# A change to a kernel

A Trainium2 kernel in raw Bass. Each change is traced through the code before it is run; then its result is given, and at the end why.

## The inputs

From the reference program:

~~~python
kernel_name = 'mk_recurrent_d2_jaxref_r4_da5a5f'
~~~

The reference program's inputs, by name, type and shape:

~~~text
L0_attn_x: float32 [8, 512, 256]
L0_attn_Wq: float32 [256, 1024]
L0_attn_Wk: float32 [256, 1024]
L0_attn_Wv: float32 [256, 1024]
L0_attn_Wo: float32 [1024, 256]
L0_attn_bo: float32 [256]
L0_ffn_w_gate: int32 [768, 256]
L0_ffn_w_up: int32 [768, 256]
L0_ffn_w_down: int32 [256, 768]
L1_attn_wq: float32 [256, 256]
L1_attn_bq: float32 [256]
L1_attn_wk: float32 [256, 256]
L1_attn_bk_: float32 [256]
L1_attn_wv: float32 [256, 256]
L1_attn_bv: float32 [256]
L1_attn_wo: float32 [256, 256]
L1_attn_bo: float32 [256]
L1_ffn_w1: float32 [8, 256, 704]
L1_ffn_w3: float32 [8, 256, 704]
L1_ffn_w2: float32 [8, 704, 256]
~~~

## The kernel

This version passes the check below. Parts that the changes do not touch are left out, as marked.

~~~python
from contextlib import ExitStack
import numpy as np
import concourse.bass as bass
from concourse import mybir
from concourse.alu_op_type import AluOpType as ALU
ACT = mybir.ActivationFunctionType
AXX = mybir.AxisListType.X
F32 = mybir.dt.float32
F32R = mybir.dt.float32r
BF16 = mybir.dt.bfloat16
I32 = mybir.dt.int32
P = 128
B, T, C = 8, 512, 256
NT = T // P
NC = C // P
EPS = 1e-5
H0, D0 = 16, 64
NP0 = H0 // 2
PC0 = 6 * D0
F0 = 768
NF0 = F0 // P
# ... lines 22 to 27 stand in the diff
FR1 = F1 - (NF1 - 1) * P
FM1 = (NF1 - 1) * P
S3 = 3 * D1
CE = T // E1
SOFF = [0, 128, 384, 768]
PTOFF = [0, 512, 1024, 896]
NEG = -1.0e30
def rope_tables():
    inv = (np.float32(1.0) / np.float32(10000.0) ** (np.arange(0, D0, 2, dtype=np.float32) / np.float32(D0))).astype(np.float32)
    ang = (np.arange(T, dtype=np.float32)[:, None] * inv[None, :]).astype(np.float32).astype(np.float64)
    t = np.stack([np.cos(ang), -np.sin(ang), np.sin(ang)], 1).astype(np.float32)
    return np.ascontiguousarray(t.reshape(NT, P, 3, D0 // 2).transpose(1, 0, 2, 3))
class Names:
    pass
class Mem:
    def __init__(self, nc, ctx):
        self.nc, self.ctx = nc, ctx
    def sb(self, name, shape, dt=F32):
        return self.ctx.enter_context(self.nc.sbuf_tensor(name, shape, dt))
    def ps(self, name, shape, dt=F32):
        return self.ctx.enter_context(self.nc.psum_tensor(name, shape, dt))
    def sem(self, name):
        return self.ctx.enter_context(self.nc.semaphore(name))
# ... lines 51 to 68 left out
def load_layer0(nc, m, c, io):
# ... lines 70 to 82 left out
    with ExitStack() as ctx:
# ... lines 84 to 107 left out
        with nc.Block() as block:
# ... lines 109 to 121 left out
            def _(act):
                for i in range(NC):
# ... lines 124 to 127 left out
                    act.copy(o[:, :, 2 * D0:], v[:, :, 2 * D0:]).then_inc(hi_done, 1)
                act.wait_ge(wg_in, 16)
                act.copy(flat(c.wg), wg_int[:]).then_inc(int_cast, 1)
                act.wait_ge(wu_in, 16)
                act.copy(flat(c.wu), wu_int[:]).then_inc(int_cast, 1)
# ... lines 133 to 136 left out
                act.copy(flat(c.wd), wd_int[:]).then_inc(int_cast, 1)
# ... lines 138 to 163 left out
def layer0(nc, m, c, io):
    with ExitStack() as ctx:
# ... lines 166 to 194 left out
        sc = t.ps("sc", [P, 3, 512])
        po = t.ps("po", [P, 512])
        w = t.ps("w", [P, 4, 512])
# ... lines 198 to 213 left out
        gate_up_done = t.sem("gate_up_done")
# ... lines 215 to 247 left out
        HALF = (slice(0, D0), slice(D0, 2 * D0))
# ... lines 249 to 252 left out
        with nc.Block() as block:
# ... lines 254 to 290 left out
            def _(pe):
# ... lines 292 to 296 left out
                def gate_up(b):
                    for f in range(NF0):
                        for j, wt in enumerate((c.wg, c.wu)):
# ... lines 300 to 308 left out
                            for k in range(NC):
                                for q, xt in enumerate((xt_hi, xt_lo)):
                                    mm = pe.matmul(w[:, bank, :], wt[:, k, f * P:(f + 1) * P], xt[:, k, :],
                                                   start=(k == 0 and q == 0), stop=(k == NC - 1 and q == 1))
                            mm.then_inc(gate_up_done, 1)
                def down(b):
                    for i in range(NT):
                        pe.wait_ge(rope_mult, NT * (NP0 * b + 1) + i + 1)
                        for f in range(NF0):
# ... lines 318 to 320 left out
                            for q, hh in enumerate((ho_hi, ho_lo)):
# ... lines 322 to 496 left out
            def _(act):
# ... lines 498 to 503 left out
                def turn_x(b):
                    for k in range(NC):
                        act.wait_ge(xn_turned, NC * b + k + 1)
                        act.copy(xt_hi[:, k, :], w[:, SLOT[k], :]).then_inc(xt_hi_done, 1)
                def take_v(n, hp, i, bank):
                    act.wait_ge(proj_done, NT * n + i + 1)
                    act.copy(v_ring[:, hp % 4 * NT + i, :], w[:, bank, 4 * D0:PC0]).then_inc(v_done, 1)
                def take_qk(n, h, banks=w):
                    own, other = HALF[h], HALF[1 - h]
                    act.wait_ge(qk_turned, 2 * n + 2)
                    act.copy(qs[own, h, :], banks[own, 1, :]).then_inc(stack_hi, 1)
                    act.wait_ge(qk_turned, 2 * n + 3)
                    act.copy(k1[own, h, :], banks[own, 2, :]).then_inc(stack_hi, 1)
                def take_o(n, hp):
                    act.wait_ge(av_done, n + 2)
                    act.copy(ho_hi[:, bass.ds(hp, 1), :].rearrange("p o t -> p (o t)"), po[:, :]).then_inc(o_hi_done, 1)
                def take_p(n, first):
                    for turn, (src, at, width) in enumerate(((po if first else w[:, 3], 1024, 256), (w[:, 1], 0, 512), (w[:, 2], 512, 512))):
                        act.wait_ge(p_turned, 6 * n + turn + 1)
                        act.copy(pt[:, 0, at:at + width], src[:, 0:width]).then_inc(pt_a_copied, 1)
# ... lines 524 to 545 left out
                def round_wo(part):
                    act.wait_ge(wo_in, 16 * part + 16)
                    half = slice(part * NP0 // 2, (part + 1) * NP0 // 2)
                    act.copy(c.wo_hi[:, half], wo_raw[:]).then_inc(wo_hi_done, 1)
                def row(b, last=False):
                    n = b * NP0
                    for f in range(NF0 + 1):
                        if f < NF0:
                            act.wait_ge(gate_up_done, 2 * NF0 * b + 2 * f + 1)
# ... lines 555 to 557 left out
                        if f > 0:
                            act.wait_ge(hid_done, NF0 * b + f)
                            act.copy(ho_hi[:, f - 1, :], hid[:, (f - 1) % 2, :]).then_inc(hid_hi_done, 1)
# ... lines 561 to 570 left out
                    for i in range(NT):
                        act.wait_ge(down_done, NT * b + i + 1)
                        act.copy(gate[:, i, :], w[:, FOUR[i], 0:C]).then_inc(g_done, 1)
# ... lines 574 to 585 left out
                act.copy(nmax[:, 0, 0:1], c.ident[:, 0:1]).then_inc(exp_done, 4)
# ... lines 587 to 592 left out
            def _(dve):
# ... lines 594 to 612 left out
                def take_p(n):
                    for j, (at, width) in enumerate(((0, 512), (512, 512), (1024, 256))):
# ... lines 615 to 673 left out
                def rest_wo(part):
                    half = slice(part * NP0 // 2, (part + 1) * NP0 // 2)
# ... lines 676 to 680 left out
                def row(b, first=False, last=False):
                    n = b * NP0
                    for f in range(NF0 + 1):
                        if f < NF0:
                            dve.wait_ge(silu_done, NF0 * b + f + 1)
                            dve.wait_ge(gate_up_done, 2 * NF0 * b + 2 * f + 2)
# ... lines 687 to 788 left out
                for b in range(B):
                    row(b, last=b == B - 1)
def project_z(pe, c, n, s, out, xs):
    cols = slice(s * C + n % 2 * P, s * C + n % 2 * P + P)
    for k in range(NC):
        pe.matmul(out, c.w1h0[:, k, cols], xs[0][:, k, :], start=(k == 0), stop=False)
        pe.matmul(out, c.w1h0[:, k, cols], xs[1][:, k, :], start=False, stop=False)
        mm = pe.matmul(out, c.w1l0[:, k, cols], xs[0][:, k, :], start=False, stop=(k == NC - 1))
    mm.then_inc(c.z_done, 1)
def round_z(act, c, n, s, src):
    act.wait_ge(c.z_done, 2 * n + s + 1)
    if n > 0:
        act.wait_ge(c.z_stored, 96 * n)
    act.activation(c.zt[:, 0, s, :], src, ACT.Identity, bias=c.bz[:, 2 * s + n % 2:2 * s + n % 2 + 1], scale=1.0).then_inc(c.zt_hi_done, 1)
def rest_z(dve, c, n, s, src):
    dve.wait_ge(c.zt_hi_done, 2 * n + s + 1)
    dve.scalar_tensor_tensor(out=c.zt[:, 1, s, :], in0=src, scalar=c.bz[:, 2 * s + n % 2:2 * s + n % 2 + 1],
                             in1=c.zt[:, 0, s, :].bitcast(F32), op0=ALU.add, op1=ALU.subtract).then_inc(c.zt_lo_done, 1)
def store_z(sp, c, io, n):
    for s, parts in enumerate(((0, 1, 0), (0, 0, 1))):
        sp.wait_ge(c.zt_hi_done, 2 * n + s + 1)
# ... lines 810 to 822 stand in the diff
        sg, hid = sg_hid[:, 0], sg_hid[:, 1]
        SPLIT = 3
        rows = [h[:].bitcast(F32).rearrange("p f t -> p (f t)")[:, r * NT * C:(r + 1) * NT * C] for h in (hh, hl) for r in range(3)]
        rows += [sg_hid[:, r].rearrange("p s t -> p (s t)") for r in range(2)]
        xa = [r.rearrange("p (t c) -> p t c", c=C) for r in rows]
        xn = c.zt[:].bitcast(F32).rearrange("p l w n -> p (l w n)").rearrange("p (r t n) -> p r t n", r=2, t=NT)
        aggr = t.sb("aggr1", [P, B * NT, 2])
        dev = t.sb("dev1", [P, B * NT])
        rstd = t.sb("rstd1", [P, B * NT])
        shift = t.sb("shift1", [P, B * NT])
        eps = t.sb("eps1", [P, 1])
        go = t.sb("go", [P, NT, C])
        w = t.ps("wx", [P, 4, 512])
        dn = t.ps("dn", [P, 4, 512])
        x_in = [t.sem(f"x1_in{b}") for b in range(B)]
        eps_set = t.sem("eps_set1")
        aggr_done = t.sem("aggr_done1")
        dev_done = t.sem("dev_done1")
        rstd_done = t.sem("rstd_done1")
        xn_act = t.sem("xn_act1")
        xn_dve = t.sem("xn_dve1")
# ... lines 844 to 853 left out
        gate_up_done = t.sem("gate_up_done1")
# ... lines 855 to 868 left out
        GU1 = 2 * NF1 - 1
        def rows_of(f):
            return slice(FR1, P) if f == NF1 - 1 else slice(0, P)
        def store(queue, e, i):
            queue.wait_ge(g_done, NT * e + i + 1)
            dst = io.gate1.rearrange("b (e k) c -> e b k c", e=E1)[bass.ds(e, 1), 2 * i:2 * i + 2]
            queue.dma_start(dst.rearrange("o b k c -> (o b) k c"), go[:, i, :]).then_inc(g_stored, 16)
        with nc.Block() as block:
            @block.sync
            def _(sp):
                def load13(e):
# ... lines 880 to 885 left out
                    sp.dma_start(r1[:, :, F1:FP1], w3[:, :, FM1:F1]).then_inc(w13_in, 16)
                    sp.dma_start(r3[:], w3[:, :, 0:FM1]).then_inc(w13_in, 16)
                def load2(e):
# ... lines 889 to 892 left out
                    sp.dma_start(r2[:, 0:NF1 - 1, :], io.w2[one, 0:FM1].rearrange("o (f p) n -> p (o f) n", p=P)).then_inc(w2_in, 16)
                    for h in range(2):
                        sp.dma_start(r2[h * FR1:(h + 1) * FR1, NF1 - 1:NF1, :], io.w2[one, FM1:F1].rearrange("o p n -> p o n")).then_inc(w2_in, 16)
# ... lines 896 to 901 left out
                        load13(0)
                load2(0)
                load(1)
                sp.dma_start(c.bz[:], io.bz1).then_inc(a_bias_in, 16)
                sp.dma_start(c.bv1[:], io.bv1.partition_broadcast(P)).then_inc(a_bias_in, 16)
                sp.dma_start(c.bo1[:], io.bo1.partition_broadcast(P)).then_inc(a_bias_in, 16)
                sp.wait_ge(xt_hi_done, NC * B)
                sp.dma_start(io.xt1_hi, c.xt1_hi[:].bitcast(F32)).then_inc(xt_stored, 16)
                sp.wait_ge(xt_lo_done, NC * B)
                sp.dma_start(io.xt1_lo, c.xt1_lo[:].bitcast(F32)).then_inc(xt_stored, 16)
                for e in range(E1 - 2):
                    load(e + 2)
                    for i in range(NT):
                        store(sp, e, i)
                sp.wait_ge(hi13, 2 * E1)
                sp.wait_ge(lo13, 2 * E1)
                sp.dma_start(r1[:], io.wqkv1.rearrange("(c p) n -> p c n", p=P)).then_inc(a_w_in, 16)
                sp.wait_ge(hi2, E1)
                sp.wait_ge(lo2, E1)
                sp.dma_start(r2[:, 0:NC, :], io.wo1.rearrange("(c p) n -> p c n", p=P)).then_inc(a_w_in, 16)
# ... lines 922 to 931 stand in the diff
                        pool.affine_select(out=c.sel[2 * S3:P, e, :], in_=c.sel[2 * S3:P, e, :], compare_op=ALU.not_equal, fill=1.0,
                                           base=-(row + e), pattern=[[0, T]], channel_multiplier=1).then_inc(sel_set, 1)
                    pool.wait_ge(sel_set, 3 + row)
                for e in range(E1):
                    for f in range(NF1 - 1):
                        pool.wait_ge(hid_hi_done, NF1 * e + f + 1)
                        pool.tensor_tensor(hl[:, f, :], hid[:, f % 2, :], hh[:, f, :].bitcast(F32),
                                           ALU.subtract).then_inc(hid_lo_done, 1)
            @block.scalar
            def _(act):
                def split(e, u, part):
                    if part == 0:
                        act.wait_ge(down_done, NT * (e - 1))
                    if part < 2:
                        act.wait_ge(w13_in, 48 * e + 48)
                        act.copy((w1h, w3h)[part][u][:], (r1, r3)[part][:]).then_inc(hi13, 1)
                    else:
                        act.wait_ge(w2_in, 48 * e + 48)
                        act.copy(w2h[u][:], r2[:]).then_inc(hi2, 1)
                def split_attention(part):
                    if part == 0:
                        act.wait_ge(down_done, NT * (E1 - 1))
                        act.wait_ge(a_w_in, 32)
                        act.mul(c.w1h0[:, :, 0:C], r1[:, :, 0:C], 0.25).then_inc(a_hi_done, 1)
                    elif part == 1:
                        act.copy(c.w1h0[:, :, C:], r1[:, :, C:]).then_inc(a_hi_done, 1)
                    else:
                        act.copy(c.w2h0[:, 0:NC, :], r2[:, 0:NC, :]).then_inc(a_hi_done, 1)
                def ffn(e, u, last=False):
                    for f in range(NF1 + 1):
                        if f < NF1:
                            act.wait_ge(gate_up_done, GU1 * e + 2 * f + 1)
                            if f > 1:
                                act.wait_ge(hid_done, NF1 * e + f - 1)
                            src = slice(0, FR1) if f == NF1 - 1 else slice(0, P)
                            act.activation(sg[rows_of(f), f % 2, :], w[src, 2 * f % 4, :], ACT.Silu).then_inc(silu_done, 1)
                        if f > 0:
                            act.wait_ge(hid_done, NF1 * e + f)
                            part = rows_of(f - 1)
                            act.copy(hh[part, f - 1, :], hid[part, (f - 1) % 2, :]).then_inc(hid_hi_done, 1)
# ... lines 972 to 987 left out
                def turned_hi(b):
                    for k in range(NC):
                        act.wait_ge(xn_turned, NC * b + k + 1)
                        act.copy(c.xt1_hi[:, k, b * T:(b + 1) * T], dn[:, b % 2 * NC + k, :]).then_inc(xt_hi_done, 1)
# ... lines 992 to 995 left out
                for b in range(B):
# ... lines 997 to 1005 left out
                    if b == SPLIT:
                        act.wait_ge(w13_in, 48)
                        act.copy(w1h[0][:], r1[:]).then_inc(hi13, 1)
                        act.copy(w3h[0][:], r3[:]).then_inc(hi13, 1)
                turned_hi(B - 1)
                act.wait_ge(w2_in, 48)
                act.copy(w2h[0][:], r2[:]).then_inc(hi2, 1)
                for e in range(E1):
                    ffn(e, e % 2, last=e == E1 - 1)
            @block.vector
            def _(dve):
                def split(e, u, part):
                    if part < 2:
                        dve.wait_ge(hi13, 2 * e + part + 1)
                        hi, lo, raw = ((w1h, w1l, r1), (w3h, w3l, r3))[part]
# ... lines 1021 to 1024 left out
                def split_attention(part):
# ... lines 1026 to 1033 left out
                    else:
                        dve.tensor_tensor(c.w2l0[:, 0:NC, :], r2[:, 0:NC, :], c.w2h0[:, 0:NC, :].bitcast(F32), ALU.subtract).then_inc(a_lo_done, 1)
                def ffn(e, u, last=False):
                    for f in range(NF1):
                        dve.wait_ge(silu_done, NF1 * e + f + 1)
                        dve.wait_ge(gate_up_done, GU1 * e + min(2 * f + 2, GU1))
# ... lines 1040 to 1062 left out
                def turned_lo(b):
                    for k in range(NC):
                        dve.wait_ge(xt_hi_done, NC * b + k + 1)
                        at = slice(b * T, (b + 1) * T)
# ... lines 1067 to 1083 left out
                for e in range(E1):
                    ffn(e, e % 2, last=e == E1 - 1)
# ... lines 1086 to 1088 left out
            def _(pe):
                def tokens(xt, k, e):
                    return xt[:, k, :].rearrange("p (b e k) -> p b e k", b=B, e=E1)[:, :, bass.ds(e, 1), :].rearrange("p b o k -> p b (o k)")
                def ffn(e, u, last=False):
                    pe.wait_ge(hi13, 2 * e + 2)
                    pe.wait_ge(lo13, 2 * e + 2)
                    for f in range(NF1):
                        cols = slice(f * P, (f + 1) * P)
                        for j, (wh, wl) in enumerate(((w1h, w1l), (w3h, w3l))[:1 if f == NF1 - 1 else 2]):
# ... lines 1098 to 1109 left out
                            mm.then_inc(gate_up_done, 1)
                    if last:
                        pe.wait_ge(a_hi_done, 2)
                        pe.wait_ge(a_lo_done, 2)
                        for s, ready in enumerate(((hid_done, NF1 * e + 4), (silu_done, NF1 * e + 5))):
# ... lines 1115 to 1124 left out
                            pe.matmul(dn[:, i, 0:C], a, w2h[u][:, f, :], start=(f == 0), stop=False)
                            pe.matmul(dn[:, i, 0:C], a, w2l[u][:, f, :], start=False, stop=False)
                            pe.matmul(dn[:, i, 0:C], b, w2h[u][:, f, :], start=False, stop=False)
                    f = NF1 - 1
                    pe.wait_ge(hid_hi_done, NF1 * e + NF1)
                    pe.wait_ge(tail_lo_done, e + 1)
                    for i in range(NT):
                        a = hh[:, f, i * P:(i + 1) * P]
                        pe.matmul(dn[:, i, 0:C], a, w2h[u][:, f, :], start=False, stop=False)
                        pe.matmul(dn[:, i, 0:C], a, w2l[u][:, f, :], start=False, stop=True).then_inc(down_done, 1)
                for b in range(B):
                    pe.wait_ge(xn_act, NT // 2 * (b + 1))
                    pe.wait_ge(xn_dve, NT // 2 * (b + 1))
                    if b > 1:
                        pe.wait_ge(xt_lo_done, NC * (b - 1))
                    for k in range(NC):
                        for i in range(NT):
                            mm = pe.transpose(dn[:, b % 2 * NC + k, i * P:(i + 1) * P], xn[:, b % 2, i, k * P:(k + 1) * P], c.ident[:])
                        mm.then_inc(xn_turned, 1)
                pe.wait_ge(xt_hi_done, NC * B)
                pe.wait_ge(xt_lo_done, NC * B)
# ... lines 1146 to 1152 stand in the diff
        bv, bo, sel = c.bv1, c.bo1, c.sel
        xs_hi, xs_lo = (t.sb(n, [P, 2, NC, T], F32R) for n in ("xs_hi", "xs_lo"))
# ... lines 1155 to 1162 stand in the diff
        sn = t.sb("sn", [P, NT, 4, 2 * D1], F32R)
        ou = t.sb("ou", [P, T])
        inv = t.sb("inv", [P, NT, HG, 1])
        on = t.sb("on", [P, NT, C])
        ot_hi, ot_lo = (t.sb(n, [P, NC, T], F32R) for n in ("ot_hi", "ot_lo"))
        so = t.sb("so1", [P, 2, C])
        ps = t.ps("ps", [P, 3, 512])
        pst = t.ps("pst", [P, 2, 512])
        po = t.ps("po1", [P, 512])
        w = t.ps("w1a", [P, 2, 512])
        sn_hi_done = t.sem("a_sn_hi_done")
        xs_in = [t.sem(f"a_xs_in{r}") for r in range(2)]
        xg_in = t.sem("a_xg_in")
        x_stored = t.sem("a_x_stored")
        x_done = t.sem("a_x_done")
# ... lines 1178 to 1188 stand in the diff
        n_turned = t.sem("a_n_turned")
        n_dve = t.sem("a_n_dve")
        n_act = t.sem("a_n_act")
        st_done = t.sem("a_st_done")
        exp_done = t.sem("a_exp_done")
        vs_done = t.sem("a_vs_done")
        av_done = t.sem("a_av_done")
        ou_done = t.sem("a_ou_done")
        o_turned = t.sem("a_o_turned")
        inv_done = t.sem("a_inv_done")
        on_done = t.sem("a_on_done")
        on_turned = t.sem("a_on_turned")
        ot_hi_done = t.sem("a_ot_hi_done")
        ot_lo_done = t.sem("a_ot_lo_done")
        out_done = t.sem("a_out_done")
        so_done = t.sem("a_so_done")
        mul_done = t.sem("a_mul_done")
        Z_PE, Z_ACT, Z_DVE = ((0, 3), (2, 1)), ((1, 0), (2, 2)), ((1, 2), (2, 3))
        V_PE, V_DVE = ((0, 1), (0, 3), (2, 1), (2, 3)), ((0, 2), (1, 0), (2, 2), (3, 0))
        O_PE, O_DVE = V_PE, V_DVE
        OBANK = (1, 0, 1, 0)
        with nc.Block() as block:
            @block.sync
            def _(sp):
                def load_xs(b):
                    sp.dma_start(xs_hi[:, b % 2].bitcast(F32), io.xt1_hi[:, :, bass.ds(b * T, T)]).then_inc(xs_in[b % 2], 16)
                    sp.dma_start(xs_lo[:, b % 2].bitcast(F32), io.xt1_lo[:, :, bass.ds(b * T, T)]).then_inc(xs_in[b % 2], 16)
                def load_xg(b):
                    for dst, src in ((x1, io.x1), (g1, io.gate1)):
                        sp.dma_start(dst[:], src[bass.ds(b, 1)].rearrange("o (t p) c -> p (o t) c", p=P)).then_inc(xg_in, 16)
                def store(b):
# ... lines 1220 to 1273 stand in the diff
                pool.memset(vs[:, :, :, D1:D1 + 1], 1.0).then_inc(vs_set, 1)
                def finish(b):
                    for i in range(NT):
                        pool.wait_ge(so_done, NT * b + i + 1)
                        if i == 0:
                            pool.wait_ge(xg_in, 32 * b + 32)
                        pool.tensor_tensor(so[:, i % 2, :], so[:, i % 2, :], g1[:, i, :], ALU.mult).then_inc(mul_done, 1)
                        pool.wait_ge(mul_done, NT * b + i + 1)
                        pool.tensor_tensor(x1[:, i, :], x1[:, i, :], so[:, i % 2, :], ALU.add).then_inc(x_done, 1)
                for b in range(B):
                    finish(b)
            @block.tensor
            def _(pe):
                def project_half(b, u, s):
                    bank = w[:, s, :]
                    if s == 0:
                        pe.wait_ge(xs_in[b % 2], 32 * (b // 2) + 32)
                    if s == 1 and (u == 1 and b > 0 or b > 1):
                        pe.wait_ge(on_done, NG1 * (b - 1) + 2 * u - 1)
                    if b == 0:
                        pe.wait_ge(vn_done, NT // 2 + s + 1)
# ... lines 1295 to 1300 left out
                    else:
                        pe.wait_ge(so_done, NT * (b - 3) + NT // 2 + s + 1)
                    project_z(pe, c, 2 * b + u, s, bank, (xs_hi[:, b % 2], xs_lo[:, b % 2]))
                def project_v(b, i):
                    if i > 1:
                        pe.wait_ge(vn_done, NT * b + i - 1)
                        if i == 2 and b > 1:
                            pe.wait_ge(on_done, NG1 * (b - 1))
                    elif b > 0:
                        pe.wait_ge(c.zt_lo_done, 4 * b + i + 1)
                    else:
                        pe.wait_ge(xs_in[0], 32)
                    for k in range(NC):
                        xh, xl = (a[:, b % 2, k, i * P:(i + 1) * P] for a in (xs_hi, xs_lo))
                        pe.matmul(w[:, i % 2, 0:C], xh, wq_hi[:, k, 2 * C:], start=(k == 0), stop=False)
                        pe.matmul(w[:, i % 2, 0:C], xh, wq_lo[:, k, 2 * C:], start=False, stop=False)
                        mm = pe.matmul(w[:, i % 2, 0:C], xl, wq_hi[:, k, 2 * C:], start=False, stop=(k == NC - 1))
                    mm.then_inc(vp_done, 1)
                def score(q, g, h, i):
                    if h == 0 and i == 0:
                        pe.wait_ge(stack_in[g], 64 * (q // NG1) + 64)
# ... lines 1322 to 1328 stand in the diff
                        pe.wait_ge(n_dve, q + 1)
# ... lines 1330 to 1336 stand in the diff
                        pe.wait_ge(exp_done, 16 * q + 17)
                        pe.wait_ge(ou_done, q)
                        pe.wait_ge(vs_done, rows_done)
                    for h in range(HG):
                        mm = pe.matmul(po[2 * D1 * h:2 * D1 * (h + 1), :], vs[:, kt, g * HG + h, :], pt[:, g % 2, h, kt, :],
                                       start=(kt == 0), stop=(kt == NT - 1))
                    if kt == NT - 1:
                        mm.then_inc(av_done, 1)
                def turn_n(q):
                    b, g = q // NG1, q % NG1
                    pe.wait_ge(sn_done, q + 1)
                    if q > 3:
                        pe.wait_ge(on_done, q - 2)
                    if q == 0:
                        pe.wait_ge(c.zt_lo_done, 3)
                    elif g == 0 and b > 1:
                        pe.wait_ge(so_done, NT * (b - 2) + 3)
                    elif g == 2 and b < B - 1:
                        pe.wait_ge(vn_done, NT * (b + 1) + 3)
                    elif g % 2 and b < B - 1:
                        pe.wait_ge(c.zt_lo_done, 2 * (2 * (b + 1) + g // 2) + 1)
# ... lines 1358 to 1360 left out
                def turn_o(q, n_turns):
                    b, g = (q + 2) // NG1, (q + 2) % NG1
                    pe.wait_ge(ou_done, q + 1)
                    pe.wait_ge(n_dve, n_turns)
                    pe.wait_ge(n_act, n_turns)
# ... lines 1366 to 1380 left out
                def turn_on(b, k):
# ... lines 1382 to 1387 left out
                    if k == 1 and b < B - 1:
                        pe.wait_ge(n_dve, NG1 * b + NG1 + 3)
                        pe.wait_ge(n_act, NG1 * b + NG1 + 3)
# ... lines 1391 to 1410 left out
                def group(b, g, first=False, last=False):
# ... lines 1412 to 1414 left out
                    for h in range(HG):
                        for i in range(NT):
                            if h < HG - 1 and more1:
                                score(q + 1, (g + 1) % NG1, h + 1, i)
                            elif h == HG - 1 and more2:
# ... lines 1420 to 1429 left out
                            if h == HG - 1 and i == 1 and more1:
                                turn_n(q + 1)
                            if h == HG - 1 and g == 1 and not first and i >= 2:
# ... lines 1433 to 1436 left out
                for n in range(HG + 1):
                    for i in range(NT):
                        score(n // HG, n // HG, n % HG, i)
# ... lines 1440 to 1452 left out
                    pe.wait_ge(on_done, g)
                    turn_o(g, q + 1)
                for k in range(NC):
                    turn_on(B - 1, k)
                for i in range(NT):
                    out_project(B - 1, i)
            @block.vector
            def _(dve):
                def maximum(q, g, h, i):
                    if h == 0 and i == 0 and not (isinstance(q, int) and q < 2):
                        dve.wait_ge(sn_done, q - 1)
                    n = 16 * q + 4 * h + i
                    dve.wait_ge(s_done, n + 1)
                    dve.tensor_reduce(nm[:, g % 2, i, h:h + 1], ps[:, n % 3, :], AXX, ALU.max, negate=True).then_inc(max_done, 1)
                def split_n(q, g):
                    dve.wait_ge(max_done, 16 * q + 17)
                    dve.wait_ge(n_turned, q)
                    v = nm[:, g % 2].rearrange("p t (a b) -> p t a b", a=2)
                    dve.tensor_copy(sn[:, :, 0:2, 0:2], v).then_inc(sn_hi_done, 1)
                    dve.wait_ge(sn_hi_done, q + 1)
# ... lines 1473 to 1479 stand in the diff
                    dve.reciprocal(inv[:], v[:, :, :, D1:D1 + 1]).then_inc(inv_done, 1)
                    dve.wait_ge(inv_done, q + 1)
                    dve.tensor_tensor(on[:, :, g * HG * D1:(g + 1) * HG * D1].rearrange("p t (h d) -> p t h d", h=HG),
                                      v[:, :, :, 0:D1], inv[:].to_broadcast([P, NT, HG, D1]), ALU.mult).then_inc(on_done, 1)
                def take_v(b, i):
                    dve.wait_ge(vp_done, NT * b + i + 1)
                    if b > 0:
                        dve.wait_ge(vs_done, b)
                    dve.tensor_tensor(vn[:, i, :], w[:, i % 2, 0:C], bv[:], ALU.add).then_inc(vn_done, 1)
                def split_ot(b, k):
                    dve.wait_ge(ot_hi_done, NC * b + k + 1)
                    dve.tensor_tensor(ot_lo[:, k, :], w[:, 1 - k, :], ot_hi[:, k, :].bitcast(F32), ALU.subtract).then_inc(ot_lo_done, 1)
                def take_out(b, i):
                    dve.wait_ge(out_done, NT * b + i + 1)
                    dve.wait_ge(x_done, NT * b + i + 1)
                    dve.tensor_tensor(so[:, i % 2, :], w[:, i % 2, 0:C], bo[:], ALU.add).then_inc(so_done, 1)
                def group(b, g, first=False, last=False):
                    q = NG1 * b + g
                    more1, more2 = (not (last and g + n >= NG1) for n in (1, 2))
                    back2 = not (first and g < 2)
                    for h in range(HG):
                        if h == HG - 1 and more1:
                            split_n(q + 1, g + 1)
                        for i in range(NT):
                            if h < HG - 1 and more1:
                                maximum(q + 1, g + 1, h + 1, i)
                            elif h == HG - 1 and more2:
                                maximum(q + 2, g, 0, i)
                            if g == 2 and h == 0 and i < NC and not first:
                                split_ot(b - 1, i)
                            if g % 2 == 0 and (h, i) in Z_DVE and not last:
                                s = Z_DVE.index((h, i))
                                rest_z(dve, c, 2 * (b + 1) + g // 2, s, w[:, s, :])
                            if g == 1 and (h, i) in V_DVE and not last:
                                take_v(b + 1, V_DVE.index((h, i)))
                            if g == 3 and (h, i) in O_DVE and not first:
                                take_out(b - 1, O_DVE.index((h, i)))
                            if h == 1 and i == 3 and back2:
# ... lines 1518 to 1524 stand in the diff
                    for i in range(NT):
                        maximum(0, 0, h, i)
                        if h == 1:
                            take_v(0, i)
                        if h == 3 and i < 2:
                            rest_z(dve, c, 1, i, w[:, i, :])
                split_n(0, 0)
                for i in range(NT):
                    maximum(1, 1, 0, i)
                take_n(0, 0)
                for b in range(B):
                    for g in range(NG1):
                        group(b, g, first=b == 0, last=b == B - 1)
                for q in (NG1 * B - 2, NG1 * B - 1):
                    take_o(q, q % NG1)
                for k in range(NC):
                    split_ot(B - 1, k)
                for i in range(NT):
                    take_out(B - 1, i)
            @block.scalar
            def _(act):
                def exps(q, g, h, i):
                    act.wait_ge(st_done, 16 * q + 4 * h + i + 1)
# ... lines 1548 to 1554 stand in the diff
                    act.copy(ou[:], po[:]).then_inc(ou_done, 1)
                def pass_v(b):
                    act.wait_ge(vn_done, NT * b + NT)
                    act.wait_ge(av_done, NG1 * b)
                    act.copy(vs[:, :, :, 0:D1], vn[:].rearrange("p t (h d) -> p t h d", d=D1)).then_inc(vs_done, 1)
                def turn_on(b, k):
                    act.wait_ge(on_turned, NC * b + k + 1)
                    act.copy(ot_hi[:, k, :], w[:, 1 - k, :]).then_inc(ot_hi_done, 1)
                def group(b, g, first=False, last=False):
                    q = NG1 * b + g
                    more1 = not (last and g + 1 >= NG1)
                    back2 = not (first and g < 2)
                    for h in range(HG):
                        if h == 0 and g == 1 and not first:
                            pass_v(b)
                        for i in range(NT):
                            exps(q, g, h, i)
                            if h == 0 and i == 0 and back2:
                                take_o(q - 2)
                            if g % 2 == 0 and (h, i) in Z_ACT and not last:
                                s = Z_ACT.index((h, i))
                                round_z(act, c, 2 * (b + 1) + g // 2, s, w[:, s, :])
                            if h == HG - 1 and i == 1 and more1:
                                take_n(q + 1, (g + 1) % NG1)
# ... lines 1579 to 1585 stand in the diff
                act.wait_ge(vs_set, 2)
                pass_v(0)
                for s in range(2):
                    round_z(act, c, 1, s, w[:, s, :])
                pick(2)
                pick(3)
                act.copy(ou[:, 0:1], c.ident[:, 0:1]).then_inc(exp_done, 1)
                take_n(0, 0)
                for b in range(B):
                    for g in range(NG1):
                        group(b, g, first=b == 0, last=b == B - 1)
                for q in (NG1 * B - 2, NG1 * B - 1):
                    take_o(q)
                for k in range(NC):
                    turn_on(B - 1, k)
def program(nc, io):
    with ExitStack() as ctx:
        m, c = Mem(nc, ctx), Names()
        c.stats1 = m.sb("stats1", [P, B * NT, 6])
        setup_constants(nc, m, c)
        with ExitStack() as inner:
            m0 = Mem(nc, inner)
            load_layer0(nc, m0, c, io)
            layer0(nc, m0, c, io)
        c.w1h0, c.w1l0 = (m.sb(n, [P, NC, FP1], F32R) for n in ("w1h0", "w1l0"))
        c.w2h0, c.w2l0 = (m.sb(n, [P, NF1, C], F32R) for n in ("w2h0", "w2l0"))
        c.zt = m.sb("zt", [P, 2, 2, T], F32R)
        c.bz = m.sb("bz", [P, 4])
        c.bv1 = m.sb("bv1", [P, C])
        c.bo1 = m.sb("bo1_sb", [P, C])
        c.sel = m.sb("sel", [P, 2, T])
        c.g_stored = m.sem("g_stored")
        c.z_done = m.sem("z_done")
# ... lines 1619 to 1624 stand in the diff
            experts(nc, c, io)
        attention1(nc, c, io)
def kernel(**inputs):
    import concourse.bacc as bacc
    from concourse.bass_utils import run_bass_kernel_spmd
    a = {k: np.asarray(v) for k, v in inputs.items()}
    wq, wk = (a[n].reshape(C, NP0, 2, D0 // 2, 2).transpose(0, 1, 2, 4, 3).reshape(C, NP0, 2 * D0)
              for n in ("L0_attn_Wq", "L0_attn_Wk"))
    wv = a["L0_attn_Wv"].reshape(C, NP0, 2 * D0)
    arrays = {
        "x": a["L0_attn_x"],
        "wqkv0": np.concatenate([wq, wk, wv], 2).reshape(C, NP0 * PC0),
        "wo0": a["L0_attn_Wo"],
        "bo0": a["L0_attn_bo"],
        "wg0": a["L0_ffn_w_gate"].T,
        "wu0": a["L0_ffn_w_up"].T,
        "wd0": a["L0_ffn_w_down"].T,
        "rope": rope_tables(),
        "wqkv1": np.concatenate([a["L1_attn_wq"].T, a["L1_attn_wk"].T, a["L1_attn_wv"].T], 1),
        "bz1": np.concatenate([a["L1_attn_bq"], a["L1_attn_bk_"]]).reshape(4, P).T,
        "bv1": a["L1_attn_bv"],
# ... lines 1646 to 1652 left out
    io = Names()
# ... lines 1654 to 1656 left out
     io.w1, io.w3, io.w2) = aps.values()
    io.x1 = nc.dram_tensor("x1_scratch", (B, T, C), F32, kind="Internal").ap()
    io.gate1 = nc.dram_tensor("gate1_scratch", (B, T, C), F32, kind="Internal").ap()
    io.xt1_hi = nc.dram_tensor("xt1_hi_scratch", (P, NC, B * T), F32, kind="Internal").ap()
    io.xt1_lo = nc.dram_tensor("xt1_lo_scratch", (P, NC, B * T), F32, kind="Internal").ap()
    io.z1 = nc.dram_tensor("z1_scratch", (2, 2, P, 3, T), F32, kind="Internal").ap()
    io.out = nc.dram_tensor("out_dram", (B, T, C), F32, kind="ExternalOutput").ap()
# ... lines 1664 to 1666 left out
~~~

## The check

Each version is built for the chip and then run in the instruction-level simulator with its race detector on. The run must end, and the outputs must be finite and agree with the reference within bounds. A version can fail by a data race, a semaphore race, a deadlock, NaN or inf, wrong values, a read of memory that it has not written, or a refusal by the build. The simulator fills memory that was never written with NaN and refuses most reads of bytes that still belong to an earlier tile.

## Change 1, to the kernel above

~~~diff
--- before.py
+++ after.py
@@ -22,6 +22,8 @@
 DEQ = 1.0 / 127.0
 H1, D1 = 16, 16
 NG1 = 4
+HG = 4
+EARLY = 1
 E1, F1 = 8, 704
 NF1 = (F1 + P - 1) // P
 FP1 = NF1 * P
@@ -810,13 +812,21 @@
         sp.wait_ge(c.zt_lo_done, 2 * n + s + 1)
         for r, part in enumerate(parts):
             sp.dma_start(io.z1[n % 2, s, :, r], c.zt[:, part, s, :].bitcast(F32)).then_inc(c.z_stored, 16)
+def load_stacks(sp, c, io, q):
+    n, g = q // 2, q % NG1
+    heads = slice(g % 2 * HG * D1, (g % 2 + 1) * HG * D1)
+    zq, zk = (io.z1[n % 2, s, heads].rearrange("(a e d) r t -> e (d r) a t", e=2, d=D1) for s in range(2))
+    for e in range(2):
+        rows = slice(e * S3, (e + 1) * S3)
+        sp.dma_start(c.qb[g][rows].bitcast(F32), zq[e]).then_inc(c.stack_in[g], 16)
+        sp.dma_start(c.kb[g][rows].rearrange("p (a e) t -> p e a t", e=2)[:, e].bitcast(F32), zk[e]).then_inc(c.stack_in[g], 16)
 def experts(nc, c, io):
     with ExitStack() as ctx:
         t = Mem(nc, ctx)
         r1, r3 = (t.sb(f"raw{n}", [P, NC, width]) for n, width in ((1, FP1), (3, FM1)))
         r2 = t.sb("raw2", [P, NF1, C])
         w1h, w1l = ((first, t.sb(n, [P, NC, FP1], F32R)) for first, n in ((c.w1h0, "w1h1"), (c.w1l0, "w1l1")))
-        w3h, w3l = (tuple(t.sb(f"{n}{u}", [P, NC, FM1], F32R) for u in range(2)) for n in ("w3h", "w3l"))
+        w3h, w3l = ((c.w30[:, s], t.sb(n, [P, NC, FM1], F32R)) for s, n in enumerate(("w3h1", "w3l1")))
         w2h, w2l = ((first, t.sb(n, [P, NF1, C], F32R)) for first, n in ((c.w2h0, "w2h1"), (c.w2l0, "w2l1")))
         hh, hl = (t.sb(n, [P, NF1, T], F32R) for n in ("hh", "hl"))
         sg_hid = t.sb("sg_hid", [P, 2, 2, T])
@@ -922,10 +932,17 @@
                 for i in range(NT):
                     store(sp, E1 - 2, i)
                 store_z(sp, c, io, 0)
+                sp.wait_ge(c.kb_zeroed, EARLY)
+                sp.wait_ge(c.z_stored, 96)
+                for q in range(EARLY):
+                    load_stacks(sp, c, io, q)
                 sp.wait_ge(xt_stored, 32)
             @block.gpsimd
             def _(pool):
                 pool.memset(c.sel[2 * S3:P], 0.0).then_inc(sel_set, 1)
+                pool.wait_ge(gate_up_done, GU1 * (E1 - 1))
+                for g in range(EARLY):
+                    pool.memset(c.kb[g][0:2 * S3].bitcast(F32), 0.0).then_inc(c.kb_zeroed, 1)
                 pool.wait_ge(sel_set, 1)
                 for row in (0, 2):
                     for e in range(2):
@@ -1146,7 +1163,6 @@
                 for e in range(E1):
                     ffn(e, e % 2, last=e == E1 - 1)
 def attention1(nc, c, io):
-    HG = H1 // NG1
     with ExitStack() as ctx:
         t = Mem(nc, ctx)
         wq_hi, wq_lo, wo_hi, wo_lo = c.w1h0, c.w1l0, c.w2h0, c.w2l0
@@ -1155,8 +1171,9 @@
         x1 = t.sb("x1_sb", [P, NT, C])
         g1 = t.sb("g1_sb", [P, NT, C])
         vn = t.sb("vn", [P, NT, C])
-        qb = t.sb("qb", [P, NG1, 2, T], F32R)
-        kb = t.sb("kb", [P, NG1, HG, T], F32R)
+        c.qb += [t.sb(f"qb{g}", [P, 2, T], F32R) for g in range(EARLY, NG1)]
+        c.kb += [t.sb(f"kb{g}", [P, HG, T], F32R) for g in range(EARLY, NG1)]
+        qb, kb = c.qb, c.kb
         vs = t.sb("vs", [P, NT, H1, 2 * D1])
         pt = t.sb("pt1", [P, 2, HG, NT, T])
         nm = t.sb("nm", [P, 2, NT, HG])
@@ -1178,11 +1195,9 @@
         zs_set = t.sem("a_zs_set")
         sel_copied = t.sem("a_sel_copied")
         vs_set = t.sem("a_vs_set")
-        kz_dve = t.sem("a_kz_dve")
-        kz_pool = t.sem("a_kz_pool")
         vp_done = t.sem("a_vp_done")
         vn_done = t.sem("a_vn_done")
-        stack_in = [t.sem(f"a_stack_in{g}") for g in range(NG1)]
+        stack_in = c.stack_in
         s_done = t.sem("a_s_done")
         max_done = t.sem("a_max_done")
         sn_done = t.sem("a_sn_done")
@@ -1220,54 +1235,46 @@
                     sp.wait_ge(x_done, NT * b + NT + 2)
                     sp.dma_start(io.out[bass.ds(b, 1)].rearrange("o (t p) c -> p (o t) c", p=P), x1[:]).then_inc(x_stored, 16)
                     sp.wait_ge(x_stored, 16 * b + 16)
-                def load_stacks(q):
-                    n, g = q // 2, q % NG1
-                    sp.wait_ge(c.z_stored, 96 * n + 96)
-                    if q < NG1:
-                        sp.wait_ge(kz_pool, g + 1)
-                    else:
-                        sp.wait_ge(st_done, 16 * (q - NG1) + 16)
-                    heads = slice(g % 2 * HG * D1, (g % 2 + 1) * HG * D1)
-                    zq, zk = (io.z1[n % 2, s, heads].rearrange("(a e d) r t -> e (d r) a t", e=2, d=D1) for s in range(2))
-                    for e in range(2):
-                        rows = slice(e * S3, (e + 1) * S3)
-                        sp.dma_start(qb[rows, g].bitcast(F32), zq[e]).then_inc(stack_in[g], 16)
-                        sp.dma_start(kb[rows, g].rearrange("p (a e) t -> p e a t", e=2)[:, e].bitcast(F32), zk[e]).then_inc(stack_in[g], 16)
                 def store_half(b, u):
                     if b > 0:
                         for g in (2 * u, 2 * u + 1):
                             sp.wait_ge(stack_in[g], 64 * b)
                     store_z(sp, c, io, 2 * b + u)
-                sp.wait_ge(kz_dve, 1)
-                load_stacks(0)
+                def load_q(q):
+                    sp.wait_ge(c.z_stored, 96 * (q // 2) + 96)
+                    if q < NG1:
+                        sp.wait_ge(c.kb_zeroed, q + 1)
+                    else:
+                        sp.wait_ge(st_done, 16 * (q - NG1) + 16)
+                    load_stacks(sp, c, io, q)
                 load_xs(0)
-                load_stacks(1)
+                if EARLY == 1:
+                    load_q(1)
                 load_xs(1)
                 store_half(0, 1)
-                load_stacks(2)
-                load_stacks(3)
+                load_q(2)
+                load_q(3)
                 sp.wait_ge(c.g_stored, 16 * NT * E1)
                 load_xg(0)
                 for b in range(B):
                     if b < B - 1:
                         store_half(b + 1, 0)
-                        load_stacks(NG1 * (b + 1))
-                        load_stacks(NG1 * (b + 1) + 1)
+                        load_q(NG1 * (b + 1))
+                        load_q(NG1 * (b + 1) + 1)
                         store_half(b + 1, 1)
-                        load_stacks(NG1 * (b + 1) + 2)
+                        load_q(NG1 * (b + 1) + 2)
                         if b < B - 2:
                             load_xs(b + 2)
-                        load_stacks(NG1 * (b + 1) + 3)
+                        load_q(NG1 * (b + 1) + 3)
                     if b > 0:
                         store(b - 1)
                         load_xg(b)
                 store(B - 1)
             @block.gpsimd
             def _(pool):
+                for g in range(EARLY, NG1):
+                    pool.memset(kb[g][0:2 * S3].bitcast(F32), 0.0).then_inc(c.kb_zeroed, 1)
                 pool.sem_inc(x_done, 2)
-                pool.memset(kb[0:2 * S3, 0, HG // 2:HG].bitcast(F32), 0.0).then_inc(kz_pool, 1)
-                for g in range(1, NG1):
-                    pool.memset(kb[0:2 * S3, g].bitcast(F32), 0.0).then_inc(kz_pool, 1)
                 pool.memset(sn[:].bitcast(F32), 0.0).then_inc(zs_set, 1)
                 pool.memset(vs[:], 0.0).then_inc(vs_set, 1)
                 pool.wait_ge(vs_set, 1)
@@ -1322,7 +1329,7 @@
                     n = 16 * q + 4 * h + i
                     if n > 2:
                         pe.wait_ge(max_done, n - 1)
-                    pe.matmul(ps[:, n % 3, :], qb[0:2 * S3, g, h // 2, i * P:(i + 1) * P], kb[0:2 * S3, g, h, :],
+                    pe.matmul(ps[:, n % 3, :], qb[g][0:2 * S3, h // 2, i * P:(i + 1) * P], kb[g][0:2 * S3, h, :],
                               start=True, stop=True).then_inc(s_done, 1)
                 def score_t(q, g, h, i):
                     if h == 0 and i == 0:
@@ -1330,7 +1337,7 @@
                         pe.wait_ge(n_act, q + 1)
                     n = 16 * q + 4 * h + i
                     pe.wait_ge(exp_done, n)
-                    pe.matmul(pst[:, i % 2, :], kb[:, g, h, i * P:(i + 1) * P], qb[:, g, h // 2, :],
+                    pe.matmul(pst[:, i % 2, :], kb[g][:, h, i * P:(i + 1) * P], qb[g][:, h // 2, :],
                               start=True, stop=True).then_inc(st_done, 1)
                 def weigh(q, g, kt, rows_done):
                     if kt == 0:
@@ -1473,7 +1480,7 @@
                     dve.tensor_tensor(sn[:, :, 0:2, 2:4], v, sn[:, :, 0:2, 0:2].bitcast(F32), ALU.subtract).then_inc(sn_done, 1)
                 def take_n(q, g):
                     dve.wait_ge(n_turned, q + 1)
-                    dve.tensor_copy(qb[2 * S3:P, g, 0, :], w[0:2 * D1, 0, :]).then_inc(n_dve, 1)
+                    dve.tensor_copy(qb[g][2 * S3:P, 0, :], w[0:2 * D1, 0, :]).then_inc(n_dve, 1)
                 def take_o(q, g):
                     dve.wait_ge(o_turned, q + 1)
                     v = w[:, OBANK[(q + 2) % NG1], :].rearrange("p (t h d) -> p t h d", t=NT, h=HG)
@@ -1518,7 +1525,6 @@
                                 take_o(q - 2, (g + 2) % NG1)
                             if h == HG - 1 and i == 1 and more1:
                                 take_n(q + 1, (g + 1) % NG1)
-                dve.memset(kb[0:2 * S3, 0, 0:HG // 2].bitcast(F32), 0.0).then_inc(kz_dve, 1)
                 dve.memset(inv[:], 0.0).then_inc(max_done, 1)
                 dve.wait_ge(zs_set, 1)
                 for h in range(HG):
@@ -1548,7 +1554,7 @@
                     act.activation(pt[:, g % 2, h, i, :], pst[:, i % 2, :], ACT.Exp).then_inc(exp_done, 1)
                 def take_n(q, g):
                     act.wait_ge(n_turned, q + 1)
-                    act.copy(qb[2 * S3:P, g, 1, :], w[2 * D1:4 * D1, 0, :]).then_inc(n_act, 1)
+                    act.copy(qb[g][2 * S3:P, 1, :], w[2 * D1:4 * D1, 0, :]).then_inc(n_act, 1)
                 def take_o(q):
                     act.wait_ge(av_done, q + 1)
                     act.wait_ge(o_turned, q)
@@ -1579,7 +1585,7 @@
                             if h == HG - 1 and g == 1 and not first and i >= 2:
                                 turn_on(b - 1, i - 2)
                 def pick(g):
-                    act.copy(kb[2 * S3:P, g].rearrange("p (a e) t -> p a e t", e=2),
+                    act.copy(kb[g][2 * S3:P].rearrange("p (a e) t -> p a e t", e=2),
                              sel[2 * S3:P].unsqueeze(1).to_broadcast([P - 2 * S3, 2, 2, T])).then_inc(sel_copied, 1)
                 pick(0)
                 pick(1)
@@ -1619,6 +1625,11 @@
         c.zt_hi_done = m.sem("zt_hi_done")
         c.zt_lo_done = m.sem("zt_lo_done")
         c.z_stored = m.sem("z_stored")
+        c.w30 = m.sb("w30", [P, 2, NC, FM1], F32R)
+        c.qb = [c.w2h0[:, NC:].rearrange("p f n -> p (f n)").rearrange("p (h t) -> p h t", t=T)]
+        c.kb = [c.w30[:].rearrange("p s c n -> p (s c n)")[:, 0:HG * T].rearrange("p (h t) -> p h t", t=T)]
+        c.kb_zeroed = m.sem("kb_zeroed")
+        c.stack_in = [m.sem(f"a_stack_in{g}") for g in range(NG1)]
         with ExitStack() as inner:
             m1 = Mem(nc, inner)
             c.xt1_hi, c.xt1_lo = (m1.sb(n, [P, NC, B * T], F32R) for n in ("xt1_hi", "xt1_lo"))
~~~

### Trace

1. The diff, hunk by hunk.
 - Constants: `HG = 4` and `EARLY = 1` become module names.
 - `load_stacks` becomes a module function. It issues four DMAs from `io.z1` into `c.qb[g]` and `c.kb[g]`, incrementing `c.stack_in[g]`.
 - `experts`: `w3h[0]` and `w3l[0]` become halves of `c.w30`.
 - `experts` sync queue: waits on `c.kb_zeroed` and `c.z_stored`, then `load_stacks(0)`.
 - `experts` Pool queue: a wait on `gate_up_done` and a memset of `c.kb[0][0:96]`, placed after the `sel` memset.
 - `attention1`: the local `HG` goes. `qb` and `kb` become lists of four, with entries 1 to 3 allocated here. `kz_dve` and `kz_pool` go, and `stack_in` is shared.
 - `attention1` sync queue: `load_q` wraps the waits, and load 0 is dropped.
 - `attention1` Pool queue: memsets of `kb[1..3]`, incrementing `kb_zeroed`. The DVE memset goes.
 - PE, DVE and ACT operands are re-indexed as `qb[g]`, `kb[g]`.
 - `program`: allocates `c.w30`, the alias views, `c.kb_zeroed` and `c.stack_in`.

2. Shapes of the aliases. `FP1 = 768`, `NF1 = 6`, `FM1 = 640`, `NC = 2`, `T = 512`, `C = 256`. `c.w2h0[:, NC:]` holds 4*256 = 1024 elements, which equals `2 * T` for `qb[0]`. `c.w30` holds 2*2*640 = 2560 elements, and `[:, 0:HG * T]` takes 2048, so `kb[0]` fits. It covers all of `w3h[0]` (1280 elements) and the first 768 of `w3l[0]`. Both views are contiguous along the partition.

3. Space in `attention1`. The `kb` share falls by 8192 B and `qb` by 4096 B per partition, while the resident `w30` adds 10240 B. The net is 2048 B less. In `experts` `w30` replaces two tiles of the same total, so nothing grows there.

4. Does the early memset overwrite weights still in use? `w3h[0]` and `w3l[0]` serve even experts, the last being e = 6. The printed PE loop increments `gate_up_done` once per group: two for f = 0..4 and one for f = 5, giving 11, and `GU1 = 2 * NF1 - 1` = 11. The wait is `pool.wait_ge(gate_up_done, GU1 * (E1 - 1))` = 77, which means every group of experts 0 to 6 is complete. Expert 7 uses index 1. As protection of those bytes the threshold is right.

5. Does `load_stacks(0)` overwrite `w2h0[:, 2:]` too soon? Its last readers are the down matmuls of expert 6. The z projections read `c.w1h0`, whose attention values ACT writes only after `act.wait_ge(down_done, NT * (E1 - 1))` = 28. PE waits `a_hi_done >= 2` before projecting, and the sync queue waits `z_stored >= 96`, which follows the projections. The attention output weights go to `c.w2h0[:, 0:NC, :]`, which is disjoint. The alias is protected by this chain.

6. DMA counts. `store_z` issues two s values times three parts, so 6*16 = 96, matching the wait. That full count means the data has landed, as the Trainium skill's DMA page states. `stack_in[0]` then reaches 4*16 = 64, which is `64 * (q // NG1) + 64` for q = 0. `kb_zeroed` is 1 from the early memset, and 2 to 4 from the Pool memsets for g = 1..3. `load_q(1)` needs 2, and so on. The waits agree.

7. The Pool queue's position of the new wait. After the change the queue reads, in order:
 `pool.memset(c.sel[2 * S3:P], 0.0).then_inc(sel_set, 1)`
 `pool.wait_ge(gate_up_done, GU1 * (E1 - 1))`
 the memset of `c.kb[0]`
 the `affine_select` pairs
 then `for e in range(E1)` with `pool.tensor_tensor(hl[:, f, :], ...).then_inc(hid_lo_done, 1)`.
 The question is whether `gate_up_done` can reach 77 before any `hl` is produced. An engine's stream is in order, so while Pool waits no later Pool instruction is issued. `hid_lo_done` stays at 0 and `hl[:, 0..4, :]` is not written by this loop.

8. By hand, first trip, expert 0. PE passes `hi13 >= 2` and `lo13 >= 2`. It can issue at most the 11 gate and up groups of its printed loop, so `gate_up_done` is at most 11. ACT produces `sg`, DVE produces `hid`, and ACT copies `hh` and increments `hid_hi_done`. Pool should now answer `hid_hi_done >= 1` with `hl[:, 0, :]`, but it is held at 77.
 PE next comes to the down product of expert 0, whose third term is `pe.matmul(dn[:, i, 0:C], b, w2h[u][:, f, :], ...)`, beside `a` with `w2h` and `w2l`. By the form of the split, `b` is the low part `hl`. The lines that bind `b` and wait for it, 1115 to 1124, are left out.

9. Could PE go on without `hl`? The bytes of `hl[:, f, :]` for f = 0..4 are written in this phase by Pool, and `hid_lo_done` is the increment attached to that write. The starting version passes with the race detector on, so a wait that orders the Pool write of expert 0 before PE's read must exist. The DVE rewrite of `hid[:, f % 2, :]` at f + 2 likewise needs Pool's read of `hid` to be finished. Either dependency leads to Pool's first `tensor_tensor`.
 In PE's printed program the down product of expert 0 stands before the gate groups of expert 1, since `ffn(e, e % 2, ...)` is called once per e. The Trainium skill's tensor-engine page says that only LDWEIGHTS are pulled ahead, while MATMULs stay in program order. So `gate_up_done` cannot rise past 11 until Pool produces `hl` for expert 0.

10. The cycle: Pool waits for `gate_up_done >= 77`. That needs experts 1 to 6 on PE, which need the down product of expert 0. That needs `hid_lo_done` from Pool, which stands behind the wait. The middle case confirms it: for e = 3 the count would be 44, still under 77, with Pool's work for experts 0 to 2 already required. Only if the wait stood after Pool's e = 6 work would the count be reachable. No other engine increments `hid_lo_done` in the printed lines.

11. Remaining places. `pick(0)` writes rows 96 to 127 of `kb[0]` and the DMAs write rows 0 to 95, so they are disjoint. `take_n` writes `qb[g]` rows 96 to 127 from the same 32-row PSUM slices as before, with one index moved. The removed DVE memset of `kb` group 0 is replaced by the early Pool memset, which covers all `HG` heads of `kb[0][0:96]`. `dve.memset(inv[:], ...)` keeps its `max_done` increment. None of these is reached if step 10 holds.

12. Weighing. The aliasing, counts and shapes close. The fault is the placement of one wait at the head of an in-order queue whose later work feeds the very count being awaited. It does not depend on timing and arises in the first expert, before the aliased buffers are touched. A data race would require PE and DVE not to wait for Pool, which a clean starting version rules out. The forecast is that the kernel stops for ever in expert 0.

Verdict before the run: it deadlocks (chance of passing: 3 in 100).

### Result

The version deadlocked.

~~~text
DeadlockException: Deadlock detected!
simulate(): machine quiescent with 34 timeline(s) still parked — deadlock:
  core 0 I-18426: parked on SemWait { wait: SyncWait { sync_type: semaphore, id: 195, ant_name: Some("hi13"), wait_mode: sem_ge_imm, wait_value: Some(4), wait_reg: None }, receive_overhead_ns: 0 }
  core 0 I-18568: parked on SemWait { wait: SyncWait { sync_type: semaphore, id: 199, ant_name: Some("gate_up_done1"), wait_mode: sem_ge_imm, wait_value: Some(77), wait_reg: None }, receive_overhead_ns: 35 }
  core 0 I-18755: parked on SemWait { wait: SyncWait { sync_type: semaphore, id: 201, ant_name: Some("hid_done1"), wait_mode: sem_ge_imm, wait_value: Some(3), wait_reg: None }, receive_overhead_ns: 8 }
  core 0 I-19217: parked on SemWait { wait: SyncWait { sync_type: semaphore, id: 203, ant_name: Some("hid_lo_done1"), wait_mode: sem_ge_imm, wait_value: Some(1), wait_reg: None }, receive_overhead_ns: 7 }
  core 0 I-19614: parked on SemWait { wait: SyncWait { sync_type: semaphore, id: 201, ant_name: Some("hid_done1"), wait_mode: sem_ge_imm, wait_value: Some(3), wait_reg: None }, receive_overhead_ns: 29 }
[cut]
~~~

## Trying a fix

Step 10 found Pool's part of this cycle. `gate_up_done1` at 77 is Pool's wait, and `hid_lo_done1` at 1 is the unanswered low part of expert 0. `hi13` at 4 is a wait for expert 1. The message is cut. The early clearing must follow Pool's work for experts 0 to 6.

~~~diff
--- before.py
+++ after.py
@@ -941,7 +941,4 @@
             def _(pool):
                 pool.memset(c.sel[2 * S3:P], 0.0).then_inc(sel_set, 1)
-                pool.wait_ge(gate_up_done, GU1 * (E1 - 1))
-                for g in range(EARLY):
-                    pool.memset(c.kb[g][0:2 * S3].bitcast(F32), 0.0).then_inc(c.kb_zeroed, 1)
                 pool.wait_ge(sel_set, 1)
                 for row in (0, 2):
@@ -955,4 +952,7 @@
                         pool.tensor_tensor(hl[:, f, :], hid[:, f % 2, :], hh[:, f, :].bitcast(F32),
                                            ALU.subtract).then_inc(hid_lo_done, 1)
+                pool.wait_ge(gate_up_done, GU1 * (E1 - 1))
+                for g in range(EARLY):
+                    pool.memset(c.kb[g][0:2 * S3].bitcast(F32), 0.0).then_inc(c.kb_zeroed, 1)
             @block.scalar
             def _(act):
~~~

Pool now issues every `hl` part before it waits for 77, so that wait holds back no producer of its count. The same wait still guards the `w30` bytes, and `load_stacks` still follows `kb_zeroed` within the phase. Counts and space do not change. The remaining risk is a fault behind the deadlock, in the reused `w2h0` and `w30` bytes or in left-out waits, but the printed chains cover both aliases, so a pass is likely. Chance of passing: 86 in 100.

The patched version passed the check.

The run confirms that the move removes the deadlock and shows no second fault (the patched version was not run on a chip). It cures the fault and keeps the aliasing. It gives up some earliness, since the memset now follows Pool's expert 7 subtractions, and by then the kept wait is already met. The sentence before the patch, "must follow Pool's work for experts 0 to 6", is too strong: expert 6's groups precede its down product on PE.

## Why change 1 failed

The rule comes from the code: a wait on an in-order queue must not depend on work behind it on that queue. Before the change no such wait existed. `kb` had its own bytes in `attention1`, and its memsets stood there on Pool and DVE, with no expert work behind them. A chip would hang too, because the cycle lies in the semaphore program itself.

The trace in hindsight. The forecast was right. Steps 7 and 10 decided it: Pool's wait for 77 stands before all its `hl` work.

Step 10 says "Only if the wait stood after Pool's e = 6 work would the count be reachable". The patched version waits later still, after expert 7's part of the loop. Expert 6's eleven groups all precede its down product on PE, so not all of Pool's e = 6 work is needed; likely its first blocks suffice (not run).

Step 12 says "before the aliased buffers are touched"; `act.copy(w3h[0][:], r3[:])` has already written those bytes as weights. The `qb` and `kb` uses are unreached.

Steps 8 and 9 rest on left-out lines. The message confirms a wait for `hid_lo_done1`. Two waits for `hid_done1` >= 3 point to a stop of PE likely among expert 0's gate and up groups, ahead of the down product, so step 8's "PE next comes to the down product of expert 0" is likely false. Pool's part of the cycle stays the same. The patched version keeps the aliasing and passes, which bears out steps 2 to 6.

To carry over. When a wait is added to an in-order queue, list the work behind the wait on that queue and check whether the awaited count can be reached without it.
